# A change to a kernel

A Trainium2 kernel in raw Bass. Each change is traced through the code before it is run; then its result is given, and at the end why.

## The inputs

From the reference program:

~~~python
kernel_name = 'mk_adj_resnorm_d1_adj_r2_7d141e'
_drawn_inputs = setup_inputs
def setup_inputs(seed: int=0):
    np.random.seed(seed)
    _w = jnp.asarray
    def _rec_inputs():
        import jax
        import jax.numpy as jnp
        _gk = jax.random.key(seed)
        x = -0.0001538 + 1 * jax.random.normal(jax.random.fold_in(_gk, 1), (128, 128, 384), jnp.float32)
        _a = jax.random.bernoulli(jax.random.fold_in(_gk, 2), 0.125, (128, 128, 128))
        _a = jnp.logical_or(_a, jnp.swapaxes(_a, -1, -2))
        _a = jnp.logical_or(_a, jnp.eye(128, dtype=bool))
        adj = _a
        return (x, adj)
    x, adj = _rec_inputs()
    def _L0_gnn_setup():
        import jax, jax.numpy as jnp
        import numpy as np
        B, S, H = (4, 1024, 384)
        NUM_HEADS = 6
        HEAD_SIZE = H // NUM_HEADS
        NEG = -9000000000000000.0
        def _heads(x):
            b, s, _ = x.shape
            return x.reshape(b, s, NUM_HEADS, HEAD_SIZE).transpose(0, 2, 1, 3)
        key = jax.random.key(seed)
        ks = jax.random.split(key, 10)
        seq_inputs = jax.random.normal(ks[0], (B, S, H), dtype=jnp.float32)
        gm = jax.random.randint(ks[1], (B, S, S), 0, 2) > 0
        graph_mask = gm | jnp.eye(S, dtype=bool)[None]
        sc = 1.0 / np.sqrt(H)
        Wq = jax.random.normal(ks[2], (H, H), dtype=jnp.float32) * sc
        bq = jnp.zeros((H,), dtype=jnp.float32)
        Wk = jax.random.normal(ks[3], (H, H), dtype=jnp.float32) * sc
        bk = jnp.zeros((H,), dtype=jnp.float32)
        Wv = jax.random.normal(ks[4], (H, H), dtype=jnp.float32) * sc
        bv = jnp.zeros((H,), dtype=jnp.float32)
        Wf = jax.random.normal(ks[5], (H, H), dtype=jnp.float32) * sc
        bf = jnp.zeros((H,), dtype=jnp.float32)
        return {'seq_inputs': seq_inputs, 'Wq': Wq, 'bq': bq, 'Wk': Wk, 'bk': bk, 'Wv': Wv, 'bv': bv, 'Wf': Wf, 'bf': bf, 'graph_mask': graph_mask}
    _L0_gnn_all = _L0_gnn_setup()
    _L0_gnn_in = {k: v for k, v in _L0_gnn_all.items() if k in ('Wq', 'bq', 'Wk', 'bk', 'Wv', 'bv', 'Wf', 'bf')}
    del _L0_gnn_all
    return {'x': x, 'adj': adj, 'L0_gnn_Wq': _L0_gnn_in['Wq'], 'L0_gnn_bq': _L0_gnn_in['bq'], 'L0_gnn_Wk': _L0_gnn_in['Wk'], 'L0_gnn_bk': _L0_gnn_in['bk'], 'L0_gnn_Wv': _L0_gnn_in['Wv'], 'L0_gnn_bv': _L0_gnn_in['bv'], 'L0_gnn_Wf': _L0_gnn_in['Wf'], 'L0_gnn_bf': _L0_gnn_in['bf']}
def setup_inputs(seed=0):
    import zlib
    import numpy as np
    out = dict(_drawn_inputs(seed))
    spreads = {'L0_gnn_bq': (0.0, 0.337),
     'L0_gnn_bk': (0.0, 0.8),
     'L0_gnn_bv': (0.0, 0.1),
     'L0_gnn_bf': (0.0, 0.1)}
    factors = {}
    for name, (base, spread) in spreads.items():
        noise = np.random.default_rng([zlib.crc32(name.encode()), seed]).standard_normal(out[name].shape)
        drawn = base * np.exp(spread * noise) if base else spread * noise
        out[name] = jnp.asarray(drawn.astype(out[name].dtype))
    for name, factor in factors.items():
        out[name] = (out[name] * factor).astype(out[name].dtype)
    return out
~~~

## The kernel

This version passes the check below.

~~~python
from contextlib import ExitStack
import concourse.bass as bass
from concourse import mybir
F32 = mybir.dt.float32
F32R = mybir.dt.float32r
U8 = mybir.dt.uint8
ALU = mybir.AluOpType
ACT = mybir.ActivationFunctionType
GRAPHS, TOK, HID = 128, 128, 384
HEAD = 64
HEADS = HID // HEAD
CH = HID // 128
GROUP = 2
RING = 4
NEG = -9000000000000000.0
EPS = 1e-05
FLOAT_MAX = 3.4028234663852886e38
FIRST, LAST = -5, GRAPHS + 2
QK_CHUNKS = ((("q", 0), ("k", 0), ("q", 1)), (("k", 1), ("q", 2), ("k", 2)))
class Slot:
    def __init__(self, n):
        self.n, self.j = n, n % RING
    def at(self, d):
        return self.n + d
    def turn(self, d, ring):
        return 16 * ((self.n + d) // ring) + 16
    def has(self, d):
        return 0 <= self.n + d < GRAPHS
    def after(self, d):
        return self.n >= d
    def qk(self):
        return -2 <= self.n < GRAPHS - 2
    def half(self, d):
        return (self.j + d) % 2
    def parity(self, d):
        return (self.j + d) % 4 // 2
SLOTS = tuple(Slot(n) for n in range(FIRST, LAST))
def build(nc, x, adj, Wq, bq, Wk, bk, Wv, bv, Wf, bf, out):
    with ExitStack() as ctx:
        def sb(name, shape, dt=F32):
            return ctx.enter_context(nc.sbuf_tensor(name, shape, dt))
        def ps(name, shape):
            return ctx.enter_context(nc.psum_tensor(name, shape, F32))
        def sem(name):
            return ctx.enter_context(nc.semaphore(name))
        stage = {w: sb(f"stage_{w}", [128, CH, HID]) for w in "qkvf"}
        w_hi = {w: sb(f"w{w}_hi", [128, CH, HID], F32R) for w in "qkvf"}
        w_lo = {w: sb(f"w{w}_lo", [128, CH, HID], F32R) for w in "qkvf"}
        b_col = {w: sb(f"b{w}_col", [128, CH]) for w in "qkv"}
        bf_row = sb("bf_row", [128, HID])
        out_bias = sb("out_bias", [128, HID])
        bv_rows = sb("bv_rows", [128, CH, 128])
        ident = sb("ident", [128, 128])
        minus_half = sb("minus_half", [128, 1])
        x_in = sb("x_in", [TOK, RING, HID])
        x_bf = sb("x_bf", [TOK, RING, HID])
        adj_in = sb("adj_in", [TOK, RING, TOK], U8)
        edge_bias = sb("edge_bias", [TOK, 2, TOK])
        xt_hi = sb("xt_hi", [128, 2, CH, GROUP * TOK], F32R)
        xt_lo = sb("xt_lo", [128, 2, CH, GROUP * TOK], F32R)
        q_hi = sb("q_hi", [128, 2, CH, GROUP * TOK], F32R)
        q_lo = sb("q_lo", [128, 2, CH, GROUP * TOK], F32R)
        k_hi = sb("k_hi", [128, 2, CH, GROUP, 2 * TOK], F32R)
        k_lo = sb("k_lo", [128, 2, CH, GROUP, 2 * TOK], F32R)
        v_hi = sb("v_hi", [TOK, 2, HID], F32R)
        v_lo = sb("v_lo", [TOK, 2, HID], F32R)
        neg_scores = sb("neg_scores", [TOK, HEADS * TOK])
        neg_max = sb("neg_max", [TOK, 2, HEADS])
        probs = sb("probs", [TOK, 2, HEADS * TOK])
        prob_sum = sb("prob_sum", [TOK, 2, HEADS])
        prob_inv = sb("prob_inv", [TOK, 2, HEADS])
        pt_hi = sb("pt_hi", [TOK, HEADS * TOK], F32R)
        pt_lo = sb("pt_lo", [TOK, HEADS * TOK], F32R)
        ctx_hi = sb("ctx_hi", [128, CH, TOK], F32R)
        ctx_lo = sb("ctx_lo", [128, CH, TOK], F32R)
        resid = sb("resid", [TOK, 2, HID])
        stats = sb("stats", [TOK, 6])
        mean_var = sb("mean_var", [TOK, 2, 2])
        var_eps = sb("var_eps", [TOK, 2])
        rstd = sb("rstd", [TOK, 2])
        normed = sb("normed", [TOK, 2, HID])
        sc_ps = ps("sc_ps", [TOK, 1024])
        pc_ps = ps("pc_ps", [128, 1024])
        a_ps = ps("a_ps", [128, 512])
        b_ps = ps("b_ps", [128, 512])
        c_ps = ps("c_ps", [128, 512])
        o_ps = ps("o_ps", [TOK, 512])
        qk_ps = (a_ps, b_ps, c_ps)
        w_loaded = {w: sem(f"w{w}_loaded") for w in "qkvf"}
        biases_loaded = sem("biases_loaded")
        ident_zeroed, ident_made, consts_made = sem("ident_zeroed"), sem("ident_made"), sem("consts_made")
        keys_zeroed = sem("keys_zeroed")
        q_scaled = sem("q_scaled")
        ones_made, bv_repeated, bv_projected = sem("ones_made"), sem("bv_repeated"), sem("bv_projected")
        out_bias_made = sem("out_bias_made")
        w_hi_made, w_lo_made = sem("w_hi_made"), sem("w_lo_made")
        x_loaded = [sem(f"x_loaded{j}") for j in range(RING)]
        adj_loaded = [sem(f"adj_loaded{j}") for j in range(RING)]
        stored = [sem(f"stored{j}") for j in range(2)]
        scores_done = [sem(f"scores_done{i}") for i in range(2)]
        pt_done = [sem(f"pt_done{i}") for i in range(2)]
        qk_done = [sem(f"qk_done{c}") for c in range(CH)]
        ctx_done, proj_done, xt_done, v_done = sem("ctx_done"), sem("proj_done"), sem("xt_done"), sem("v_done")
        exp_done = sem("exp_done")
        pt_hi_done = [sem(f"pt_hi_done{i}") for i in range(2)]
        qk_hi_done = [sem(f"qk_hi_done{c}") for c in range(CH)]
        ctx_hi_done, xt_hi_done, v_hi_done = sem("ctx_hi_done"), sem("xt_hi_done"), sem("v_hi_done")
        masked = [sem(f"masked{p}") for p in range(CH)]
        pt_lo_done = [sem(f"pt_lo_done{i}") for i in range(2)]
        qk_lo_done = [sem(f"qk_lo_done{c}") for c in range(CH)]
        ctx_lo_done, xt_lo_done, v_lo_done = sem("ctx_lo_done"), sem("xt_lo_done"), sem("v_lo_done")
        inv_done, resid_done, stats_done = sem("inv_done"), sem("resid_done"), sem("stats_done")
        mean_done, normed_done = sem("mean_done"), sem("normed_done")
        edges_done, x_bf_done, probs_done = sem("edges_done"), sem("x_bf_done"), sem("probs_done")
        eps_added, rstd_done = sem("eps_added"), sem("rstd_done")
        block = ctx.enter_context(nc.Block())
        @block.sync
        def _(sp):
            for w, W in (("q", Wq), ("k", Wk), ("v", Wv), ("f", Wf)):
                sp.dma_start(stage[w][:], W.rearrange("(c p) n -> p c n", p=128)).then_inc(w_loaded[w], 16)
            for w, b in (("q", bq), ("k", bk), ("v", bv)):
                sp.dma_start(b_col[w][:], b.rearrange("(c p) -> p c", p=128),
                             allow_slow_non_contiguous=True).then_inc(biases_loaded, 16)
            sp.dma_start(bf_row[:], bf.rearrange("(a n) -> a n", a=1).partition_broadcast(128)).then_inc(biases_loaded, 16)
            def slot(s):
                if s.has(5):
                    jx = (s.j + 1) % RING
                    if s.after(-1):
                        sp.wait_ge(xt_done, s.at(2))
                        sp.wait_ge(x_bf_done, s.at(2))
                    sp.dma_start(x_in[:, jx, :], x[s.at(5)]).then_inc(x_loaded[jx], 16)
                if s.has(4):
                    if s.after(0):
                        sp.wait_ge(edges_done, s.at(1))
                    sp.dma_start(adj_in[:, s.j, :], adj[s.at(4)]).then_inc(adj_loaded[s.j], 16)
                if s.has(-2):
                    sp.wait_ge(normed_done, s.at(-1))
                    sp.dma_start(out[s.at(-2)], normed[:, s.half(0), :]).then_inc(stored[s.half(0)], 16)
            for s in SLOTS:
                slot(s)
            for j in range(2):
                sp.wait_ge(stored[j], 16 * GRAPHS // 2)
        @block.gpsimd
        def _(pool):
            nc.gpsimd.memset(ident[:], 0.0).then_inc(ident_zeroed, 1)
            pool.wait_ge(ident_zeroed, 1)
            nc.gpsimd.affine_select(out=ident[:], in_=ident[:], compare_op=ALU.not_equal, fill=1.0, base=0,
                                    pattern=[[-1, 128]], channel_multiplier=1).then_inc(ident_made, 1)
            nc.gpsimd.memset(minus_half[:], -0.5).then_inc(consts_made, 1)
            pool.wait_ge(consts_made, 1)
            pool.wait_ge(out_bias_made, 1)
            def slot(s):
                if s.has(2):
                    jb = (s.j + 2) % RING
                    pool.wait_ge(x_loaded[jb], s.turn(2, RING))
                    if s.after(2):
                        pool.wait_ge(resid_done, s.at(-1))
                    nc.gpsimd.tensor_tensor(x_bf[:, jb, :], x_in[:, jb, :], out_bias[:], ALU.add).then_inc(x_bf_done, 1)
                if s.has(1):
                    ja = (s.j + 1) % RING
                    pool.wait_ge(adj_loaded[ja], s.turn(1, RING))
                    if s.after(1):
                        pool.wait_ge(masked[CH - 1], s.at(0))
                    nc.gpsimd.tensor_scalar(edge_bias[:, s.half(1), :], adj_in[:, ja, :], -1.0, -NEG,
                                            ALU.add, ALU.mult).then_inc(edges_done, 1)
                if s.has(-2):
                    h = s.half(0)
                    pool.wait_ge(mean_done, s.at(-1))
                    nc.gpsimd.tensor_scalar(var_eps[:, h:h + 1], mean_var[:, h, 1:2], EPS, None,
                                            ALU.add).then_inc(eps_added, 1)
                    pool.wait_ge(eps_added, s.at(-1))
                    nc.gpsimd.tensor_tensor(rstd[:, h:h + 1], var_eps[:, h:h + 1], minus_half[:],
                                            ALU.pow).then_inc(rstd_done, 1)
                if s.has(0):
                    pool.wait_ge(inv_done, s.at(1))
                    p = probs[:, s.half(0), :].rearrange("q (h k) -> q h k", h=HEADS)
                    r = prob_inv[:, s.half(0), :].unsqueeze(2).to_broadcast([TOK, HEADS, TOK])
                    nc.gpsimd.tensor_tensor(p, p, r, ALU.mult).then_inc(probs_done, 1)
            for s in SLOTS:
                slot(s)
        @block.scalar
        def _(act):
            pc3 = pc_ps[:, 0:CH * 256].rearrange("p (c n) -> p c n", c=CH)
            for i, w in enumerate("qkvf"):
                if w == "q":
                    act.wait_ge(q_scaled, 1)
                else:
                    act.wait_ge(w_loaded[w], 16)
                nc.scalar.copy(w_hi[w][:], stage[w][:]).then_inc(w_hi_made, 1)
            act.wait_ge(q_scaled, 2)
            act.wait_ge(biases_loaded, 64)
            def exps(s, p):
                act.wait_ge(masked[p], s.at(1))
                for h in (2 * p, 2 * p + 1):
                    cols = slice(h * TOK, (h + 1) * TOK)
                    last = nc.scalar.activation(probs[:, s.half(0), cols], neg_scores[:, cols], ACT.Exp, scale=-1.0,
                                         bias=neg_max[:, s.half(0), h:h + 1],
                                         accum_out=prob_sum[:, s.half(0), h:h + 1])
                if p == CH - 1:
                    last.then_inc(exp_done, 1)
            def qk_hi(s, i):
                par, (w, c) = s.parity(2), QK_CHUNKS[s.j % 2][i]
                src = qk_ps[i][:, 0:GROUP * TOK]
                act.wait_ge(qk_done[i], s.at(3))
                if w == "q":
                    nc.scalar.activation(q_hi[:, par, c, :], src, ACT.Identity,
                                         bias=b_col["q"][:, c:c + 1]).then_inc(qk_hi_done[i], 1)
                else:
                    for h in range(2):
                        rows = slice(HEAD * h, HEAD * (h + 1))
                        last = nc.scalar.activation(
                            k_hi[rows, par, c, :, h * TOK:(h + 1) * TOK],
                            src[rows, :].rearrange("p (g t) -> p g t", g=GROUP), ACT.Identity,
                            bias=b_col["k"][rows, c:c + 1])
                    last.then_inc(qk_hi_done[i], 1)
            def slot(s):
                if s.has(-1):
                    for part, cols in enumerate((slice(0, 512), slice(512, 768))):
                        act.wait_ge(pt_done[part], s.at(0))
                        nc.scalar.copy(pt_hi[:, cols], pc_ps[:, cols]).then_inc(pt_hi_done[part], 1)
                if s.has(0):
                    exps(s, 0)
                if s.qk():
                    qk_hi(s, 0)
                    qk_hi(s, 1)
                if s.has(0):
                    exps(s, 1)
                if s.has(-1):
                    act.wait_ge(ctx_done, s.at(0))
                    for h in range(2):
                        rows = slice(HEAD * h, HEAD * (h + 1))
                        last = nc.scalar.copy(ctx_hi[rows], pc3[rows, :, h * TOK:(h + 1) * TOK])
                    last.then_inc(ctx_hi_done, 1)
                if s.has(0):
                    exps(s, 2)
                if s.qk():
                    qk_hi(s, 2)
                if s.has(4):
                    act.wait_ge(xt_done, s.at(5))
                    nc.scalar.copy(xt_hi[:, s.parity(0), :, s.half(0) * TOK:(s.half(0) + 1) * TOK],
                                   a_ps[:, 0:HID].rearrange("p (c t) -> p c t", c=CH)).then_inc(xt_hi_done, 1)
                if s.has(1):
                    act.wait_ge(v_done, s.at(2))
                    nc.scalar.copy(v_hi[:, s.half(1), :], b_ps[:, 0:HID]).then_inc(v_hi_done, 1)
            for s in SLOTS:
                slot(s)
        @block.vector
        def _(dve):
            pc3 = pc_ps[:, 0:CH * 256].rearrange("p (c n) -> p c n", c=CH)
            k_zero = [t[rows, :, :, :, cols] for t in (k_hi, k_lo)
                      for rows, cols in ((slice(0, 64), slice(TOK, 2 * TOK)), (slice(64, 128), slice(0, TOK)))]
            for t in k_zero:
                for par in range(2):
                    last = nc.vector.memset(t[:, par].rearrange("p c g k -> p (c g) k").bitcast(F32), 0.0)
            last.then_inc(keys_zeroed, 1)
            dve.wait_ge(w_loaded["q"], 16)
            nc.vector.tensor_scalar(stage["q"][:], stage["q"][:], 0.125, None, ALU.mult).then_inc(q_scaled, 1)
            dve.wait_ge(biases_loaded, 64)
            nc.vector.tensor_scalar(b_col["q"][:], b_col["q"][:], 0.125, None, ALU.mult).then_inc(q_scaled, 1)
            nc.vector.memset(bv_rows[:], 1.0).then_inc(ones_made, 1)
            dve.wait_ge(ones_made, 1)
            for c in range(CH):
                nc.vector.tensor_scalar(bv_rows[:, c, :], bv_rows[:, c, :], b_col["v"][:, c:c + 1], None,
                                        ALU.mult).then_inc(bv_repeated, 1)
            for i, w in enumerate("qkvf"):
                dve.wait_ge(w_hi_made, i + 1)
                nc.vector.tensor_tensor(w_lo[w][:], stage[w][:], w_hi[w][:].bitcast(F32),
                                        ALU.subtract).then_inc(w_lo_made, 1)
            dve.wait_ge(bv_projected, 1)
            nc.vector.tensor_tensor(out_bias[:], o_ps[:, 0:HID], bf_row[:], ALU.add).then_inc(out_bias_made, 1)
            def masked_max(s, p):
                for h in (2 * p, 2 * p + 1):
                    cols = slice(h * TOK, (h + 1) * TOK)
                    last = nc.vector.tensor_tensor_reduce(
                        out=neg_scores[:, cols], in0=sc_ps[:, cols], in1=edge_bias[:, s.half(0), :], scale=-1.0,
                        scalar=FLOAT_MAX, op0=ALU.add, op1=ALU.min,
                        accum_out=neg_max[:, s.half(0), h:h + 1])
                last.then_inc(masked[p], 1)
            def qk_lo(s, i):
                par, (w, c) = s.parity(2), QK_CHUNKS[s.j % 2][i]
                src = qk_ps[i][:, 0:GROUP * TOK]
                dve.wait_ge(qk_hi_done[i], s.at(3))
                if w == "q":
                    nc.vector.scalar_tensor_tensor(out=q_lo[:, par, c, :], in0=src, scalar=b_col["q"][:, c:c + 1],
                                                   in1=q_hi[:, par, c, :].bitcast(F32), op0=ALU.add,
                                                   op1=ALU.subtract).then_inc(qk_lo_done[i], 1)
                else:
                    for h in range(2):
                        rows, cols = slice(HEAD * h, HEAD * (h + 1)), slice(h * TOK, (h + 1) * TOK)
                        last = nc.vector.scalar_tensor_tensor(
                            out=k_lo[rows, par, c, :, cols], in0=src[rows, :].rearrange("p (g t) -> p g t", g=GROUP),
                            scalar=b_col["k"][rows, c:c + 1], in1=k_hi[rows, par, c, :, cols].bitcast(F32),
                            op0=ALU.add, op1=ALU.subtract)
                    last.then_inc(qk_lo_done[i], 1)
            def slot(s):
                if s.has(0):
                    dve.wait_ge(edges_done, s.at(1))
                    if s.after(1):
                        dve.wait_ge(exp_done, s.at(0))
                    dve.wait_ge(scores_done[0], s.at(1))
                    masked_max(s, 0)
                    masked_max(s, 1)
                    dve.wait_ge(scores_done[1], s.at(1))
                    masked_max(s, 2)
                if s.has(-2):
                    h = s.half(0)
                    dve.wait_ge(proj_done, s.at(-1))
                    dve.wait_ge(x_bf_done, s.at(-1))
                    nc.vector.tensor_tensor(resid[:, h, :], o_ps[:, 0:HID], x_bf[:, (s.j - 2) % RING, :],
                                            ALU.add).then_inc(resid_done, 1)
                if s.has(-1):
                    for part, cols in enumerate((slice(0, 512), slice(512, 768))):
                        dve.wait_ge(pt_hi_done[part], s.at(0))
                        nc.vector.tensor_tensor(pt_lo[:, cols], pc_ps[:, cols], pt_hi[:, cols].bitcast(F32),
                                                ALU.subtract).then_inc(pt_lo_done[part], 1)
                if s.has(-2):
                    h = s.half(0)
                    dve.wait_ge(resid_done, s.at(-1))
                    nc.vector.bn_stats(stats[:], resid[:, h, :]).then_inc(stats_done, 1)
                if s.qk():
                    qk_lo(s, 0)
                if s.has(-2):
                    dve.wait_ge(stats_done, s.at(-1))
                    nc.vector.bn_aggr(mean_var[:, h, :], stats[:]).then_inc(mean_done, 1)
                if s.qk():
                    qk_lo(s, 1)
                if s.has(-2):
                    dve.wait_ge(rstd_done, s.at(-1))
                    if s.after(4):
                        dve.wait_ge(stored[h], s.turn(-4, 2))
                    nc.vector.tensor_scalar(normed[:, h, :], resid[:, h, :], mean_var[:, h, 0:1], rstd[:, h:h + 1],
                                            ALU.subtract, ALU.mult).then_inc(normed_done, 1)
                if s.has(-1):
                    dve.wait_ge(ctx_hi_done, s.at(0))
                    for h in range(2):
                        rows = slice(HEAD * h, HEAD * (h + 1))
                        last = nc.vector.tensor_tensor(ctx_lo[rows], pc3[rows, :, h * TOK:(h + 1) * TOK],
                                                       ctx_hi[rows].bitcast(F32), ALU.subtract)
                    last.then_inc(ctx_lo_done, 1)
                if s.has(0):
                    dve.wait_ge(exp_done, s.at(1))
                    nc.vector.reciprocal(prob_inv[:, s.half(0), :], prob_sum[:, s.half(0), :]).then_inc(inv_done, 1)
                if s.qk():
                    qk_lo(s, 2)
                if s.has(4):
                    dve.wait_ge(xt_hi_done, s.at(5))
                    cols = slice(s.half(0) * TOK, (s.half(0) + 1) * TOK)
                    nc.vector.tensor_tensor(xt_lo[:, s.parity(0), :, cols],
                                            a_ps[:, 0:HID].rearrange("p (c t) -> p c t", c=CH),
                                            xt_hi[:, s.parity(0), :, cols].bitcast(F32),
                                            ALU.subtract).then_inc(xt_lo_done, 1)
                if s.has(1):
                    dve.wait_ge(v_hi_done, s.at(2))
                    nc.vector.tensor_tensor(v_lo[:, s.half(1), :], b_ps[:, 0:HID],
                                            v_hi[:, s.half(1), :].bitcast(F32), ALU.subtract).then_inc(v_lo_done, 1)
            for s in SLOTS:
                slot(s)
        @block.tensor
        def _(pe):
            def product(out_ps, pairs):
                for i, (s_hi, s_lo, m_hi, m_lo) in enumerate(pairs):
                    nc.tensor.matmul(out_ps, s_hi, m_hi, start=(i == 0), stop=False)
                    nc.tensor.matmul(out_ps, s_lo, m_hi, start=False, stop=False)
                    last = nc.tensor.matmul(out_ps, s_hi, m_lo, start=False, stop=(i == len(pairs) - 1))
                return last
            def scores(s):
                par = s.parity(0)
                here = slice(s.half(0) * TOK, (s.half(0) + 1) * TOK)
                pe.wait_ge(qk_lo_done[CH - 1], s.at(2 if s.j % 2 == 0 else 1))
                if s.after(1):
                    pe.wait_ge(masked[CH - 1], s.at(0))
                for p in range(CH):
                    last = product(sc_ps[:, p * 256:(p + 1) * 256],
                                   [(q_hi[:, par, p, here], q_lo[:, par, p, here],
                                     k_hi[:, par, p, s.half(0), :], k_lo[:, par, p, s.half(0), :])])
                    if p >= 1:
                        last.then_inc(scores_done[p - 1], 1)
            def transposed_probs(s):
                pe.wait_ge(probs_done, s.at(0))
                if s.after(2):
                    pe.wait_ge(ctx_lo_done, s.at(-1))
                for h in range(HEADS):
                    cols = slice(h * TOK, (h + 1) * TOK)
                    last = nc.tensor.transpose(pc_ps[:, cols], probs[:, s.half(1), cols], ident[:])
                    if h in (3, HEADS - 1):
                        last.then_inc(pt_done[h // 4], 1)
            def qk_products(s, i):
                par, (w, c) = s.parity(2), QK_CHUNKS[s.j % 2][i]
                cols = slice(c * 128, (c + 1) * 128)
                if i == 0:
                    if s.has(3):
                        pe.wait_ge(xt_lo_done, s.at(4))
                    else:
                        pe.wait_ge(qk_lo_done[0], s.at(2))
                elif i == 1 and s.after(0):
                    pe.wait_ge(v_lo_done, s.at(1))
                elif s.after(-1):
                    pe.wait_ge(qk_lo_done[i], s.at(2))
                product(qk_ps[i][:, 0:GROUP * TOK],
                        [(w_hi[w][:, ci, cols], w_lo[w][:, ci, cols], xt_hi[:, par, ci, :], xt_lo[:, par, ci, :])
                         for ci in range(CH)]).then_inc(qk_done[i], 1)
            def context(s):
                v = s.half(1)
                pe.wait_ge(pt_lo_done[0], s.at(0))
                pe.wait_ge(pt_lo_done[1], s.at(0))
                pe.wait_ge(v_lo_done, s.at(0))
                for p in range(CH):
                    two = slice(p * 128, (p + 1) * 128)
                    moving = slice(p * 256, (p + 1) * 256)
                    last = product(pc_ps[:, moving],
                                   [(v_hi[:, v, two], v_lo[:, v, two], pt_hi[:, moving], pt_lo[:, moving])])
                last.then_inc(ctx_done, 1)
            def projection(s):
                pe.wait_ge(ctx_lo_done, s.at(-1))
                if s.after(3):
                    pe.wait_ge(resid_done, s.at(-2))
                product(o_ps[:, 0:HID], [(ctx_hi[:, c, :], ctx_lo[:, c, :], w_hi["f"][:, c, :], w_lo["f"][:, c, :])
                                         for c in range(CH)]).then_inc(proj_done, 1)
            def transposed_x(s):
                pe.wait_ge(x_loaded[s.j], s.turn(4, RING))
                if s.qk():
                    pe.wait_ge(qk_lo_done[0], s.at(3))
                elif s.after(-3):
                    pe.wait_ge(xt_lo_done, s.at(4))
                for c in range(CH):
                    cols = slice(c * 128, (c + 1) * 128)
                    last = nc.tensor.transpose(a_ps[:, cols], x_in[:, s.j, cols], ident[:])
                last.then_inc(xt_done, 1)
            def values(s):
                here = slice(s.half(1) * TOK, (s.half(1) + 1) * TOK)
                par = s.parity(1)
                if s.qk():
                    pe.wait_ge(qk_lo_done[1], s.at(3))
                else:
                    pe.wait_ge(v_lo_done, s.at(1))
                product(b_ps[:, 0:HID], [(xt_hi[:, par, c, here], xt_lo[:, par, c, here], w_hi["v"][:, c, :],
                                          w_lo["v"][:, c, :]) for c in range(CH)]).then_inc(v_done, 1)
            pe.wait_ge(ident_made, 1)
            pe.wait_ge(keys_zeroed, 1)
            pe.wait_ge(bv_repeated, CH)
            pe.wait_ge(w_loaded["f"], 16)
            for c in range(CH):
                last = nc.tensor.matmul(o_ps[:, 0:HID], bv_rows[:, c, :], stage["f"][:, c, :], start=(c == 0),
                                        stop=(c == CH - 1))
            last.then_inc(bv_projected, 1)
            pe.wait_ge(out_bias_made, 1)
            pe.wait_ge(w_lo_made, 4)
            def slot(s):
                if s.has(0):
                    scores(s)
                if s.has(-2):
                    projection(s)
                if s.has(-1):
                    transposed_probs(s)
                if s.qk():
                    qk_products(s, 0)
                    qk_products(s, 1)
                if s.has(-1):
                    context(s)
                if s.qk():
                    qk_products(s, 2)
                if s.has(4):
                    transposed_x(s)
                if s.has(1):
                    values(s)
            for s in SLOTS:
                slot(s)
_INS = ["x", "adj"] + [f"L0_gnn_{n}" for n in ("Wq", "bq", "Wk", "bk", "Wv", "bv", "Wf", "bf")]
def kernel(**inputs):
    import numpy as _np
    import concourse.bacc as _bacc
    from concourse import mybir as _mybir
    from concourse.bass_utils import run_bass_kernel_spmd as _run
    nc = _bacc.Bacc("TRN2", target_bir_lowering=False, num_devices=1)
    arrays, args = {}, []
    for name in _INS:
        a = _np.ascontiguousarray(inputs[name])
        arrays[f"in_{name}_dram"] = a
        args.append(nc.dram_tensor(f"in_{name}_dram", a.shape, _mybir.dt.from_np(a.dtype), kind="ExternalInput").ap())
    args.append(nc.dram_tensor("out_dram", (GRAPHS, TOK, HID), F32, kind="ExternalOutput").ap())
    build(nc, *args)
    r = _run(nc, [arrays], core_ids=[0])
    return r.results[0]["out_dram"]
~~~

## The check

Each version is built for the chip and then run in the instruction-level simulator with its race detector on. The run must end, and the outputs must be finite and agree with the reference within bounds. A version can fail by a data race, a semaphore race, a deadlock, NaN or inf, wrong values, a read of memory that it has not written, or a refusal by the build. The simulator fills memory that was never written with NaN and refuses most reads of bytes that still belong to an earlier tile. The race detector takes semaphore waits and drains, with what follows from them, as order. Queue order serves between TensorE's matmuls and transposes, except in the row-tile case below; on another engine it does not order a compute instruction's write after an earlier compute instruction's read, whatever the distance. It also counts as data races, when nothing orders them, two engines on one PSUM bank and 32-partition quadrant, reads included; two matmuls from different row tiles of one tiling mode into one bank and quadrant; and two Pool instructions in which different Q7 cores both read or both write the same 16 partitions, the cores being counted from each operand's start partition. A wait on an engine's compute instruction covers its earlier compute instructions. Most reads of SBUF or PSUM bytes last written under another tensor's name are refused, padding included.

## Change 1, to the kernel above

~~~diff
--- before.py
+++ after.py
@@ -60,8 +60,8 @@
         xt_lo = sb("xt_lo", [128, 2, CH, GROUP * TOK], F32R)
         q_hi = sb("q_hi", [128, 2, CH, GROUP * TOK], F32R)
         q_lo = sb("q_lo", [128, 2, CH, GROUP * TOK], F32R)
-        k_hi = sb("k_hi", [128, 2, CH, GROUP, 2 * TOK], F32R)
-        k_lo = sb("k_lo", [128, 2, CH, GROUP, 2 * TOK], F32R)
+        k_hi = sb("k_hi", [128, 2, CH, GROUP * TOK], F32R)
+        k_lo = sb("k_lo", [128, 2, CH, GROUP * TOK], F32R)
         v_hi = sb("v_hi", [TOK, 2, HID], F32R)
         v_lo = sb("v_lo", [TOK, 2, HID], F32R)
         neg_scores = sb("neg_scores", [TOK, HEADS * TOK])
@@ -89,7 +89,6 @@
         w_loaded = {w: sem(f"w{w}_loaded") for w in "qkvf"}
         biases_loaded = sem("biases_loaded")
         ident_zeroed, ident_made, consts_made = sem("ident_zeroed"), sem("ident_made"), sem("consts_made")
-        keys_zeroed = sem("keys_zeroed")
         q_scaled = sem("q_scaled")
         ones_made, bv_repeated, bv_projected = sem("ones_made"), sem("bv_repeated"), sem("bv_projected")
         out_bias_made = sem("out_bias_made")
@@ -202,17 +201,9 @@
                 par, (w, c) = s.parity(2), QK_CHUNKS[s.j % 2][i]
                 src = qk_ps[i][:, 0:GROUP * TOK]
                 act.wait_ge(qk_done[i], s.at(3))
-                if w == "q":
-                    nc.scalar.activation(q_hi[:, par, c, :], src, ACT.Identity,
-                                         bias=b_col["q"][:, c:c + 1]).then_inc(qk_hi_done[i], 1)
-                else:
-                    for h in range(2):
-                        rows = slice(HEAD * h, HEAD * (h + 1))
-                        last = nc.scalar.activation(
-                            k_hi[rows, par, c, :, h * TOK:(h + 1) * TOK],
-                            src[rows, :].rearrange("p (g t) -> p g t", g=GROUP), ACT.Identity,
-                            bias=b_col["k"][rows, c:c + 1])
-                    last.then_inc(qk_hi_done[i], 1)
+                hi = {"q": q_hi, "k": k_hi}[w]
+                nc.scalar.activation(hi[:, par, c, :], src, ACT.Identity,
+                                     bias=b_col[w][:, c:c + 1]).then_inc(qk_hi_done[i], 1)
             def slot(s):
                 if s.has(-1):
                     for part, cols in enumerate((slice(0, 512), slice(512, 768))):
@@ -247,12 +238,6 @@
         @block.vector
         def _(dve):
             pc3 = pc_ps[:, 0:CH * 256].rearrange("p (c n) -> p c n", c=CH)
-            k_zero = [t[rows, :, :, :, cols] for t in (k_hi, k_lo)
-                      for rows, cols in ((slice(0, 64), slice(TOK, 2 * TOK)), (slice(64, 128), slice(0, TOK)))]
-            for t in k_zero:
-                for par in range(2):
-                    last = nc.vector.memset(t[:, par].rearrange("p c g k -> p (c g) k").bitcast(F32), 0.0)
-            last.then_inc(keys_zeroed, 1)
             dve.wait_ge(w_loaded["q"], 16)
             nc.vector.tensor_scalar(stage["q"][:], stage["q"][:], 0.125, None, ALU.mult).then_inc(q_scaled, 1)
             dve.wait_ge(biases_loaded, 64)
@@ -271,8 +256,9 @@
             def masked_max(s, p):
                 for h in (2 * p, 2 * p + 1):
                     cols = slice(h * TOK, (h + 1) * TOK)
+                    at = (h % 2) * 512 + p * TOK
                     last = nc.vector.tensor_tensor_reduce(
-                        out=neg_scores[:, cols], in0=sc_ps[:, cols], in1=edge_bias[:, s.half(0), :], scale=-1.0,
+                        out=neg_scores[:, cols], in0=sc_ps[:, at:at + TOK], in1=edge_bias[:, s.half(0), :], scale=-1.0,
                         scalar=FLOAT_MAX, op0=ALU.add, op1=ALU.min,
                         accum_out=neg_max[:, s.half(0), h:h + 1])
                 last.then_inc(masked[p], 1)
@@ -280,18 +266,10 @@
                 par, (w, c) = s.parity(2), QK_CHUNKS[s.j % 2][i]
                 src = qk_ps[i][:, 0:GROUP * TOK]
                 dve.wait_ge(qk_hi_done[i], s.at(3))
-                if w == "q":
-                    nc.vector.scalar_tensor_tensor(out=q_lo[:, par, c, :], in0=src, scalar=b_col["q"][:, c:c + 1],
-                                                   in1=q_hi[:, par, c, :].bitcast(F32), op0=ALU.add,
-                                                   op1=ALU.subtract).then_inc(qk_lo_done[i], 1)
-                else:
-                    for h in range(2):
-                        rows, cols = slice(HEAD * h, HEAD * (h + 1)), slice(h * TOK, (h + 1) * TOK)
-                        last = nc.vector.scalar_tensor_tensor(
-                            out=k_lo[rows, par, c, :, cols], in0=src[rows, :].rearrange("p (g t) -> p g t", g=GROUP),
-                            scalar=b_col["k"][rows, c:c + 1], in1=k_hi[rows, par, c, :, cols].bitcast(F32),
-                            op0=ALU.add, op1=ALU.subtract)
-                    last.then_inc(qk_lo_done[i], 1)
+                hi, lo = {"q": (q_hi, q_lo), "k": (k_hi, k_lo)}[w]
+                nc.vector.scalar_tensor_tensor(out=lo[:, par, c, :], in0=src, scalar=b_col[w][:, c:c + 1],
+                                               in1=hi[:, par, c, :].bitcast(F32), op0=ALU.add,
+                                               op1=ALU.subtract).then_inc(qk_lo_done[i], 1)
             def slot(s):
                 if s.has(0):
                     dve.wait_ge(edges_done, s.at(1))
@@ -370,9 +348,12 @@
                 if s.after(1):
                     pe.wait_ge(masked[CH - 1], s.at(0))
                 for p in range(CH):
-                    last = product(sc_ps[:, p * 256:(p + 1) * 256],
-                                   [(q_hi[:, par, p, here], q_lo[:, par, p, here],
-                                     k_hi[:, par, p, s.half(0), :], k_lo[:, par, p, s.half(0), :])])
+                    for i, (q, k) in enumerate(((q_hi, k_hi), (q_lo, k_hi), (q_hi, k_lo))):
+                        for h in range(2):
+                            rows = slice(HEAD * h, HEAD * (h + 1))
+                            last = nc.tensor.matmul(sc_ps[:, h * 512 + p * TOK:h * 512 + (p + 1) * TOK],
+                                                    q[rows, par, p, here], k[rows, par, p, here],
+                                                    start=(i == 0), stop=(i == 2))
                     if p >= 1:
                         last.then_inc(scores_done[p - 1], 1)
             def transposed_probs(s):
@@ -436,7 +417,6 @@
                 product(b_ps[:, 0:HID], [(xt_hi[:, par, c, here], xt_lo[:, par, c, here], w_hi["v"][:, c, :],
                                           w_lo["v"][:, c, :]) for c in range(CH)]).then_inc(v_done, 1)
             pe.wait_ge(ident_made, 1)
-            pe.wait_ge(keys_zeroed, 1)
             pe.wait_ge(bv_repeated, CH)
             pe.wait_ge(w_loaded["f"], 16)
             for c in range(CH):
~~~

### Trace

1. The diff, hunk by hunk.
- `k_hi`, `k_lo`: shape goes from [128, 2, CH, GROUP, 256] to [128, 2, CH, 256], F32R.
- `keys_zeroed` semaphore is removed.
- ScalarE `qk_hi`: one activation for q or k, all 128 partitions, bias `b_col[w]`.
- VectorE: the `k_zero` memsets and their increment are removed.
- `masked_max`: `in0` becomes `sc_ps[:, at:at + TOK]`, `at = (h % 2) * 512 + p * TOK`.
- `qk_lo`: one scalar_tensor_tensor for q or k.
- `scores`: 6 matmuls per p, K=64, rows 0-63 and 64-127, into sc_ps columns h*512 + p*128.
- TensorE: `pe.wait_ge(keys_zeroed, 1)` is removed.

2. Shapes. `sc_ps` is [128, 1024] fp32, 4096 bytes, two banks: columns 0-511 and 512-1023. PSUM total is 2+2+1+1+1+1 = 8 banks, so every tensor starts on a bank edge, and head parity 0 goes to the first bank of sc_ps, parity 1 to the second. p = 0, 1, 2 use columns 0-127, 128-255, 256-383 of each. SBUF shrinks, so no space question arises.

3. Matmul operands. `q[rows, par, p, here]` is [64, 128], the stationary operand, K=64, M=128. `k[rows, par, p, here]` is [64, 128], moving, N=128. Output [128, 128] at a 512-byte offset, inside one bank. Both operands start at the same partition, 0 or 64, which are allowed row tile positions, and both are F32R. Is the element layout right? After qk_hi, `src` column g*128 + t goes to `hi[:, par, c, g*128+t]`; `here` is `half(0)*128 ...`, the g of this graph. The old code used `k_hi[:, par, p, s.half(0), :]`, the same g. Values match: head 2p+h is rows 64h..64h+63 of chunk p, and sc_ps at h*512+p*128 holds q·k for head 2p+h. `masked_max` for h' in (2p, 2p+1) has h' % 2 equal to 0 or 1, `at` = 0+p*128 or 512+p*128. The indices agree.

4. Do the two row tiles collide? Matmuls alternate h=0 (row tile at 0, bank S0) and h=1 (row tile at 64, bank S1). Within scores, row tile 0 writes only S0 and row tile 64 only S1. So two different row tiles of the 64-row mode never share a bank. The other products use full 128 rows, and write pc, a, b, c, o banks, never sc_ps. No conflict among TensorE writes.

5. Accumulation bits. For p=0, h=0: start on S0, columns 0-127, clears the bits of the whole bank, all four quadrants as M=128. Order of issue in S0: p=0 i=0 (start), i=1, i=2, then p=1 i=0 (start). Group p=0 has closed by the time p=1 starts. The h=1 matmuls interleave but go to S1, a different zero region. So no two groups are open in one bank. The cleared bits of p=0 leave its data intact.

6. PSUM bank conflict between TensorE and VectorE. Before, p occupied columns p*256..p*256+255, so p=0 and 1 sat in the first bank and p=2 in the second. `scores_done[0]` was raised after p=1, which meant the first bank was finished, and `scores_done[1]` after p=2. The code still has
`if p >= 1: last.then_inc(scores_done[p - 1], 1)`,
and VectorE has `dve.wait_ge(scores_done[0], s.at(1))`, `masked_max(s, 0)`, `masked_max(s, 1)`, `dve.wait_ge(scores_done[1], s.at(1))`, `masked_max(s, 2)`.
Now p=2 writes S0 columns 256-383 and S1 columns 768-895. After `scores_done[0]` (p=1's last matmul), masked_max(s, 0) reads S0 columns 0-127 and S1 columns 512-639, while TensorE may be writing p=2 to the same banks, all four quadrants.

7. Does anything order p=2's matmuls against those reads? At n=0: TensorE waits `qk_lo_done[2] >= 2` (j=0 even), no `masked` wait as `after(1)` is false. It then issues 18 matmuls with no wait between p=1 and p=2. VectorE waits `edges_done >= 1`, `scores_done[0] >= 1`, then reads S0. Nothing orders p=2's six matmuls before or after masked_max(0) and masked_max(1). VectorE's wait on `scores_done[1]` stands only in front of masked_max(s, 2). At n=64 the wait `masked[2] >= 64` covers the preceding slot only; within the slot the same gap is open. At n=127 likewise.

8. Might the timing hide it? The detector goes by order from waits, not by time overlap: "two engines on one PSUM bank and 32-partition quadrant, reads included". The Trainium skill on PSUM states that TensorE write with VectorE read in one bank × quadrant raises a collision even at disjoint columns, and that guarding must be by bank × quadrant. The reads cover all 128 partitions, so the quadrants are shared. This is a conflict on every schedule.

9. Remaining: row-tile completion order. `scores_done[p-1]` sits on i=2, h=1, the last issued; the h=0 matmul of row tile 0 comes just before. The TensorE page says matmuls start and end in program order, so the one increment covers it.

10. The removed memsets and `keys_zeroed`. With no padding, each element of k_hi[:, par, c, :] is written by the 128-partition activation before use. QK chunks over j even (q0, k0, q1) and j odd (k1, q2, k2) fill all six per pair. First scores at n=0 need `qk_lo_done[2] >= 2`: slots n=-2 and -1 have both run, each raising it once. That is the last chunk in VectorE order; earlier chunks are covered by VectorE's chain, and VectorE's qk_lo waits on ScalarE's qk_hi. All bytes are written. No other wait named `keys_zeroed`.

11. `b_col["k"]` arrives by DMA counted in `biases_loaded >= 64`, which ScalarE and VectorE both wait for; q's scaling is covered on ScalarE by `q_scaled >= 2`. On VectorE the scaled b_col["q"] is written long before its use, and a wait on `qk_hi_done` follows ScalarE's wait on `q_scaled`. Closed.

12. WAR on q and k: rewriting of par happens two slots later, as before; TensorE's reads of the pair finish before the `scores_done` that VectorE waits on in program order, and ScalarE's qk_hi follows `qk_done` from later TensorE instructions. Unchanged.

13. Weighing. Layout, values, zero regions, row tiles and k's fill all close. The semaphore split that separated two banks no longer does: p=2's matmuls in both sc_ps banks are unordered with masked_max of p=0 and p=1. It would be met at n=0, the first slot with scores, before any output. The forecast is a data race, a PSUM bank conflict between TensorE and VectorE.

Verdict before the run: it fails with a data race (chance of passing: 4 in 100).

### Result

The version failed with a data race.

~~~text
PsumBankConflict: PSUM bank conflict (core 0): DVE READ(sc_ps) and the earlier PE WRITE(sc_ps) both use PSUM bank 0, partitions 0-31, and nothing orders them: the earlier instruction is PE instruction #95 and engine DVE is only synchronized with PE instructions through #90.
Prior Instruction I-10950 :  PE Matmult out=[dt.float32@sc_ps_set+256:[[1024, 128], [1, 128]]] in=[dt.float32r@k_lo_set+512:[[1536, 64], [1, 128]], dt.float32r@q_hi_set+512:[[1536, 64], [1, 128]]] start_tensor_calc=False stop_tensor_calc=True tile_size=(64, 128) tile_position=(0, 0) 
Current Instruction I-5871 : DVE TENSOR_TENSOR_REDUCE_ADD_MIN wait:S[scores_done0]>=1 out=[dt.float32@neg_scores_set:[[768, 128], [1, 128]], dt.float32@neg_max_set:[[12, 128], [1, 1]]] in=[dt.float32@sc_ps_set:[[1024, 128], [1, 128]], dt.float32@edge_bias_set:[[256, 128], [1, 128]], 340282346638528860000000000000000000000, -1] isa_opcode=174 verify=True op_name=TENSOR_TENSOR_REDUCE_ADD_MIN rd1_en=True subdim=0 shape=CustomDveShape.TTSS imm2=0.0 row=1 perf_max=0 stateful=False 
~~~

## Trying a fix

Steps 6 to 8 found it. PE #95 is the i=2, h=0 matmul of p=2, at `sc_ps` column 256; DVE reads columns 0-127 of that bank, covered only through #90, the last of p=1. A repair must place `scores_done[1]` before every score read.

~~~diff
--- before.py
+++ after.py
@@ -277,7 +277,7 @@
                         dve.wait_ge(exp_done, s.at(0))
                     dve.wait_ge(scores_done[0], s.at(1))
+                    dve.wait_ge(scores_done[1], s.at(1))
                     masked_max(s, 0)
                     masked_max(s, 1)
-                    dve.wait_ge(scores_done[1], s.at(1))
                     masked_max(s, 2)
                 if s.has(-2):
~~~

All 18 score matmuls of a slot now precede its first DVE read of either `sc_ps` bank, and the next slot's matmuls still wait for `masked[2]`. Both waits remain, so no count changes. TensorE issues its scores without any wait on this slot's maxima, so no cycle of waits appears. The remaining risk is a fault in the 64-row tiles that the first conflict hid; their banks, operand rows and buffer reuse agree in the code. Chance of passing: 92 in 100.

The patched version passed the check.

The pass confirms that, with all the slot's score matmuls done before the first maximum, the check finds no other fault; the patched version was not run on a chip. The patch cures the fault and gives up the overlap of p=2's matmuls with the first maxima. "A repair must place `scores_done[1]` before every score read" is too strong: a TensorE wait on `masked[1]` for this slot, before p=2, would order the pair too.

## Why change 1 failed

In PSUM, accesses by two engines must be ordered by bank and quadrant, not by address: the rule is in the stated check and in the Trainium skill's page on PSUM. The old layout, p * 256, protected these lines: p=0 and p=1 filled the first bank and p=2 lay in the second, so the early signal freed a whole bank. On a chip an overlap would raise `PSUM_COLLISION` and return wrong data, per that page.

The trace in hindsight. Steps 6, 7 and 8 decided it and hold. Step 8's "This is a conflict on every schedule" holds for the missing order.

Step 12's "two slots later" counts from the first read: the pair that the scores read at n=0 and n=1 is rewritten from n=2, the slot after its last read. Its conclusion stands, since the `qk_done` of n=2 comes after those scores in TensorE's order.

The patched version keeps the unpadded keys, the 64-row tiles and the removed memsets, so its pass in the simulator supports steps 3, 4, 5, 9 and 10 as far as the check goes.

To carry over. When a PSUM layout moves pieces between banks, recheck each partial completion signal: a consumer on another engine that is released early must touch only bank and quadrant pairs that the remaining matmuls do not write, even at disjoint columns, or those matmuls must wait for it.
